# A change to a kernel

A Trainium2 kernel in raw Bass. Each change is traced through the code before it is run; then its result is given, and at the end why.

## The inputs

The reference program's inputs, by name, type and shape:

~~~text
x: float32 [4, 512, 256]
fside_16xSxS_0: float32 [16, 512, 512]
cond_64: float32 [4, 64]
mask_BxS_bk0: bool [4, 512]
mask_BxS_bf1: bool [4, 512]
L0_cond_g_in: float32 [256]
L0_cond_null_attn_bias: float32 [16]
L0_cond_Wq: float32 [256, 1024]
L0_cond_Wkv: float32 [256, 128]
L0_cond_Wo: float32 [1024, 256]
L0_cond_g_out: float32 [256]
L0_ffn_weight: float32 [256, 256]
L1_cond_g_norm: float32 [256]
L1_cond_Wq: float32 [256, 1024]
L1_cond_Wkv: float32 [256, 128]
L1_cond_q_scale: float32 [64]
L1_cond_k_scale: float32 [64]
L1_cond_null_attn_bias: float32 [16]
L1_cond_w0: float32 [1, 256]
L1_cond_b0: float32 [256]
L1_cond_g0: float32 [256]
L1_cond_w1: float32 [256, 256]
L1_cond_b1: float32 [256]
L1_cond_g1: float32 [256]
L1_cond_w2: float32 [256, 16]
L1_cond_b2: float32 [16]
L1_cond_Wout: float32 [1024, 256]
L1_cond_g_out: float32 [256]
L1_ffn_w_router: float32 [256, 8]
L1_ffn_w1: float32 [8, 256, 1024]
L1_ffn_w2: float32 [8, 1024, 256]
L1_ffn_bias: float32 [1, 1, 256]
L2_cond_wt: float32 [8, 256]
L2_cond_wg: float32 [8, 64]
L2_cond_w_gate: float32 [8, 256, 128]
L2_cond_w_up: float32 [8, 256, 128]
L2_cond_w_down: float32 [8, 128, 256]
L2_cond_sw_gate: float32 [256, 256]
L2_cond_sw_up: float32 [256, 256]
L2_cond_sw_down: float32 [256, 256]
L2_ffn_Wr: float32 [256, 8]
L2_ffn_W1: float32 [8, 256, 1024]
L2_ffn_W2: float32 [8, 1024, 256]
L3_cond_g_norm: float32 [256]
L3_cond_Wq: float32 [256, 1024]
L3_cond_Wkv: float32 [256, 128]
L3_cond_q_scale: float32 [64]
L3_cond_k_scale: float32 [64]
L3_cond_null_attn_bias: float32 [16]
L3_cond_w0: float32 [1, 256]
L3_cond_b0: float32 [256]
L3_cond_g0: float32 [256]
L3_cond_w1: float32 [256, 256]
L3_cond_b1: float32 [256]
L3_cond_g1: float32 [256]
L3_cond_w2: float32 [256, 16]
L3_cond_b2: float32 [16]
L3_cond_Wout: float32 [1024, 256]
L3_cond_g_out: float32 [256]
L3_ffn_gate_w: float32 [8, 256]
L3_ffn_w1: float32 [8, 256, 512]
L3_ffn_w2: float32 [8, 512, 256]
L3_ffn_w3: float32 [8, 256, 512]
~~~

## The kernel

This version passes the check below. Parts that the changes do not touch are left out, as marked.

~~~python
from contextlib import ExitStack, contextmanager
import concourse.bass as bass
from concourse import mybir
F32 = mybir.dt.float32
BF16 = mybir.dt.bfloat16
I32 = mybir.dt.int32
U8 = mybir.dt.uint8
ALU = mybir.AluOpType
ACT = mybir.ActivationFunctionType
AX = mybir.AxisListType
ds = bass.ds
P = 128
B, S, D = 4, 512, 256
T = B * S
NT = T // P
QT = S // P
KD = D // P
H, DH = 16, 64
# ... lines 19 to 23 left out
class Memory:
# ... lines 25 to 31 left out
        for semaphore in Memory.cleared:
# ... lines 33 to 36 left out
    def sb(self, name, shape, dt=F32):
        return self.stack.enter_context(self.nc.sbuf_tensor(f"{self.prefix}_{name}", shape, dt))
    def ps(self, name, shape, dt=F32):
        return self.stack.enter_context(self.nc.psum_tensor(f"{self.prefix}_{name}", shape, dt))
    def sem(self, name):
        self.semaphores.append(self.nc.alloc_semaphore(name=f"{self.prefix}_{name}"))
        return self.semaphores[-1]
    def start_at_one(self, *semaphores):
        for semaphore in semaphores:
# ... lines 46 to 49 left out
        semaphore, value = kept.get(name) or (self.nc.alloc_semaphore(name=name), 0)
# ... lines 51 to 62 left out
def inverse_root(pool, c, value, op, constant, summed, n, ready):
    pool.tensor_scalar(value, value, constant, None, op).then_inc(summed, 1)
    pool.wait_ge(summed, n)
    pool.tensor_tensor(value, value, c.minus_half[0:value.shape[0], 0:1].to_broadcast(list(value.shape)), ALU.pow).then_inc(ready, 1)
# ... lines 67 to 69 left out
def make_constants(nc, c, x):
    with ExitStack() as stack:
        m = Memory(nc, stack, "const")
        filled = m.sem("filled")
        done = m.sem("done")
# ... lines 75 to 79 left out
        def _(pool):
            pool.memset(c.ident[:], 0.0).then_inc(filled, 1)
            pool.memset(c.before[:], 1.0).then_inc(filled, 1)
            pool.memset(c.ones_b[:], 1.0).then_inc(done, 1)
# ... lines 84 to 91 left out
def relative_bias(nc, c, layers):
    with ExitStack() as stack:
        m = Memory(nc, stack, "rel")
        J = range(len(layers))
# ... lines 96 to 105 left out
        o_ps = [h_ps[j][0:H, 0:S // D, :].rearrange("p t d -> p (t d)") for j in J]
        loaded = [m.sem(f"loaded{j}") for j in J]
        rev_stored = [m.sem(f"rev_stored{j}") for j in J]
        names = "dist_made link mv_ready rooting rstd_ready pre_ready act_ready t_ready t_copied h_ready o_ready row_ready".split()
        (dist_made, link_s, mv_ready, rooting, rstd_ready, pre_ready, act_ready, t_ready, t_copied, h_ready, o_ready, row_ready) = (m.sem(x) for x in names)
        block = stack.enter_context(nc.Block())
        N = len(layers)
        @block.sync
        def _(sp):
# ... lines 115 to 120 left out
            for j, (_, rev) in enumerate(layers):
                sp.wait_ge(row_ready, N + j + 1)
# ... lines 123 to 126 left out
        def _(pool):
            pool.iota(dist_i[:], pattern=[[-P, QT]], base=S - 1, channel_multiplier=-1).then_inc(dist_made, 1)
            for n in range(2):
                for j in J:
                    pool.wait_ge(mv_ready, QT * (N * n + j + 1))
                    inverse_root(pool, c, mv[j][:, :, 1], ALU.add, EPS, rooting, N * n + j + 1, rstd_ready)
        @block.vector
        def _(dve):
# ... lines 135 to 146 left out
            def normalise(n, j, g):
                dve.wait_ge(rstd_ready, N * n + j + 1)
                for t in range(QT):
                    nc.vector.tensor_scalar(hid[j][:, t, :], hid[j][:, t, :], mv[j][:, t, 0:1], mv[j][:, t, 1:2],
                                            ALU.subtract, ALU.mult).then_inc(link_s, 1)
                linked[0] += QT
                dve.wait_ge(link_s, linked[0])
                nc.vector.tensor_tensor(hid[j][:], hid[j][:], g[:].unsqueeze(1).to_broadcast([P, QT, D]), ALU.mult).then_inc(pre_ready, 1)
            def copy_turned(n, j):
                dve.wait_ge(t_ready, N * n + j + 1)
# ... lines 157 to 160 left out
            for j in J:
                nc.vector.memset(out_row[j][:, S:REV], NEG).then_inc(row_ready, 1)
            for j in J:
                dve.wait_ge(loaded[j], 16 * 8)
                for t in range(QT):
                    nc.vector.scalar_tensor_tensor(out=hid[j][:, t, :], in0=w0[j][:], scalar=dist[:, t:t + 1], in1=b0[j][:],
                                                   op0=ALU.mult, op1=ALU.add).then_inc(link_s, 1)
# ... lines 168 to 183 left out
            for j in J:
                dve.wait_ge(o_ready, j + 1)
                nc.vector.tensor_scalar(out_row[j][:, 0:S], o_ps[j], b2[j][:, 0:1], None, ALU.add).then_inc(row_ready, 1)
        @block.scalar
        def _(a):
            for n in range(2):
                for j in J:
                    a.wait_ge(pre_ready, N * n + j + 1)
# ... lines 192 to 195 left out
        def _(pe):
            for n in range(2):
                for j in J:
                    pe.wait_ge(act_ready, N * n + j + 1)
# ... lines 200 to 205 left out
                for j in J:
                    pe.wait_ge(t_copied, KD * (N * n + j + 1))
# ... lines 208 to 219 left out
def attention_inputs(nc, c, l, w, cond, mask, stack, block):
# ... lines 221 to 238 left out
    q_ps = [m.ps(f"q_ps{n}", [P, 2, S]) for n in range(2)]
    qt_ps = m.ps("qt_ps", [P, HP, P])
    names = "loaded cleared link xn_ready xt_ready xt_copied kv_ready kv_read kdup_ready kt_ready kt_copied wn_ready".split()
    (loaded, cleared, link_s, xn_ready, xt_ready, xt_copied, kv_ready, kv_read, kdup_ready, kt_ready, kt_copied, wn_ready) = (m.sem(s) for s in names)
    names = "mv_ready rooting rstd_ready null_summed null_floored null_root k_summed k_floored k_root q_summed q_floored q_root".split()
    (mv_ready, rooting, rstd_ready, null_summed, null_floored, null_root, k_summed, k_floored, k_root, q_summed, q_floored, q_root) = (m.sem(s) for s in names)
    names = "q_ready q_copied q_squared q_kept qt_ready qt_copied_a qt_copied_v nsn_scaled nsn_ready".split()
    (q_ready, q_copied, q_squared, q_kept, qt_ready, qt_copied_a, qt_copied_v, nsn_scaled, nsn_ready) = (m.sem(s) for s in names)
# ... lines 247 to 249 left out
    def _(sp):
# ... lines 251 to 255 left out
        sp.dma_start(wkv[:, :, 0:2 * DH], w["Wkv"].rearrange("(k p) n -> p k n", p=P)).then_inc(loaded, 16)
        sp.dma_start(wq[:], w["Wq"].rearrange("(k p) n -> p k n", p=P)).then_inc(loaded, 16)
        for n in range(2):
            sp.dma_start(mask_w[DH * n:DH * n + 1, :], mask.rearrange("b s -> (b s)").rearrange("(a n) -> a n", a=1)).then_inc(loaded, 16)
        sp.dma_start(null_bias[:], row(w["null_attn_bias"])).then_inc(loaded, 16)
    def nulls_of(b, n):
        return c.nsn[:, b, n, :]
    @block.gpsimd
    def _(pool):
        pool.memset(c.kmask[:], 0.0).then_inc(cleared, 1)
        for b in range(B):
            pool.wait_ge(mv_ready, QT * (b + 1))
            inverse_root(pool, c, mv[:, b, :, 1], ALU.add, EPS, rooting, b + 1, rstd_ready)
# ... lines 269 to 272 left out
        for b in range(B):
            if cosine:
                for j in range(QT):
# ... lines 276 to 283 left out
                    pool.tensor_tensor(nulls_of(b, j), nulls_of(b, j), qn[:, t, :], ALU.mult).then_inc(nsn_scaled, 1)
                    pool.wait_ge(nsn_scaled, t + 1)
                    pool.tensor_tensor(nulls_of(b, j), nulls_of(b, j), null_bias[:], ALU.subtract).then_inc(nsn_ready, 1)
            else:
                pool.wait_ge(kv_read, 3 * (b + 1))
                for j in range(QT):
                    pool.tensor_tensor(nulls_of(b, j), nulls_of(b, j), null_bias[:], ALU.subtract).then_inc(nsn_ready, 1)
        pool.wait_ge(nsn_ready, NT)
    @block.vector
    def _(dve):
# ... lines 294 to 298 left out
        def null_and_mask():
            dve.wait_ge(loaded, 16 * n_loads)
            if cosine:
                nc.vector.tensor_tensor(nsq[:], null_k[:], null_k[:], ALU.mult).then_inc(link_s, 1)
                nc.vector.scalar_tensor_tensor(out=ks[:], in0=qs[:], scalar=8.0, in1=ks[:], op0=ALU.mult, op1=ALU.mult).then_inc(link_s, 1)
                linked[0] += 2
                dve.wait_ge(link_s, linked[0])
                nc.vector.tensor_reduce(nn[:], nsq[:], AX.X, ALU.add).then_inc(null_summed, 1)
            dve.wait_ge(cleared, 1)
            for n in range(2):
                at = slice(DH * n, DH * n + 1)
                link(nc.vector.tensor_scalar(c.kmask[at, :, :], mask_u[at, :].rearrange("a (b s) -> a b s", b=B), 1.0, -NEG,
                                             ALU.subtract, ALU.mult))
            if cosine:
                dve.wait_ge(null_root, 1)
                link(nc.vector.scalar_tensor_tensor(out=null_k[:], in0=null_k[:], scalar=nn[:, 0:1], in1=ks[:], op0=ALU.mult, op1=ALU.mult))
            flat = wq[:].rearrange("p k (h d) -> p (k h) d", d=DH)
            pair = null_k[:].unsqueeze(1).to_broadcast([P, H, DH])
            for k in range(KD):
                link(nc.vector.scalar_tensor_tensor(out=sq[k][:], in0=flat[:, H * k:H * (k + 1), :], scalar=-1.0 if cosine else -DH ** -0.5, in1=pair,
                                                    op0=ALU.mult, op1=ALU.mult))
                nc.vector.tensor_reduce(wkv[:, k, 2 * DH:], sq[k][:], AX.X, ALU.add).then_inc(wn_ready, 1)
# ... lines 321 to 329 left out
        def normalise(b):
            dve.wait_ge(rstd_ready, b + 1)
            for t in range(QT):
                nc.vector.tensor_scalar(xn[:, QT * b + t, :], c.x[:, QT * b + t, :], mv[:, b, t, 0:1], mv[:, b, t, 1:2],
                                        ALU.subtract, ALU.mult).then_inc(xn_ready, 1)
        def square_keys(b):
            dve.wait_ge(kv_read, 3 * (b + 1))
            link(nc.vector.tensor_tensor(ksq[:], kf[:, b, :, :], kf[:, b, :, :], ALU.mult))
            nc.vector.tensor_reduce(kn[:, b, :], ksq[:], AX.X, ALU.add).then_inc(k_summed, 1)
            dve.wait_ge(k_summed, b + 1)
        def keys(b):
            dve.wait_ge(kv_read, 3 * (b + 1))
            if cosine:
                dve.wait_ge(k_root, b + 1)
                link(nc.vector.tensor_tensor(kf[:, b, :, :], kf[:, b, :, :], kn[:, b, :].unsqueeze(2).to_broadcast([P, QT, DH]), ALU.mult))
            if b >= 2:
                dve.wait_ge(kt_ready, b - 1)
            for n in range(2):
                if cosine:
                    nc.vector.tensor_tensor(kdup[b % 2][:, :, n, :], kf[:, b, :, :], ks[:].unsqueeze(1).to_broadcast([P, QT, DH]), ALU.mult).then_inc(kdup_ready, 1)
                else:
                    nc.vector.tensor_scalar(kdup[b % 2][:, :, n, :], kf[:, b, :, :], DH ** -0.5, None, ALU.mult).then_inc(kdup_ready, 1)
        def sum_q(t):
            dve.wait_ge(q_squared, t + 1)
            nc.vector.tensor_reduce(qn[:, t, :], sq[t % 2][:], AX.X, ALU.add).then_inc(q_summed, 1)
        def keep_q(t):
            dve.wait_ge(q_copied, t + 1)
            dve.wait_ge(q_root, t + 1)
            nc.vector.tensor_tensor(q_sb[t % 4][:], q_sb[t % 4][:], qn[:, t, :].unsqueeze(2).to_broadcast([P, H, DH]), ALU.mult).then_inc(q_kept, 1)
        def take_qt(n):
            b, i = wide_q[n]
            dve.wait_ge(q_ready, n + 1)
            nc.vector.tensor_copy(c.qt[:, i, S * b:S * (b + 1)], q_ps[n // 2 % 2][:, n % 2, :]).then_inc(qt_copied_v, 1)
        statistics(0)
        statistics(1)
        normalise(0)
        statistics(2)
        statistics(3)
        normalise(1)
        null_and_mask()
        for b in range(B):
            if cosine:
                for j in range(QT):
# ... lines 373 to 378 left out
                    if j == 2:
                        keys(b)
                        if b + 2 < B:
                            normalise(b + 2)
            else:
                for i in range(HP):
                    if i == 4:
                        keys(b)
                        if b + 2 < B:
                            normalise(b + 2)
# ... lines 389 to 395 left out
    def _(a):
        def take_xt(b):
            a.wait_ge(xt_ready, b + 1)
            for k in range(KD):
                nc.scalar.activation(c.xt[:, k, S * b:S * (b + 1)], x_ps[:, k, :], ACT.Copy, scale=g[:, k:k + 1]).then_inc(xt_copied, 1)
        def take_kv(b):
            a.wait_ge(kv_ready, b + 1)
            kv = x_ps[:].rearrange("p k s -> p (k s)").rearrange("p (k s) -> p k s", k=KD)[:, :, 0:2 * NULLS].rearrange("p k (t n) -> p k t n", n=NULLS)
            nc.scalar.activation(kf[:, b, :, :].rearrange("p (k t) d -> p k t d", k=KD), kv[:, :, :, 0:DH], ACT.Copy).then_inc(kv_read, 1)
            nc.scalar.activation(c.v[:, QT * b:QT * (b + 1), :].rearrange("p (k t) d -> p k t d", k=KD), kv[:, :, :, DH:2 * DH], ACT.Copy).then_inc(kv_read, 1)
            nc.scalar.activation(c.nsn[:, b, :, :].rearrange("p (k t) d -> p k t d", k=KD), kv[:, :, :, 2 * DH:], ACT.Copy).then_inc(kv_read, 1)
        def take_kt(b):
            a.wait_ge(kt_ready, b + 1)
            nc.scalar.activation(c.kt[:, b, :], x_ps[:, 0, :], ACT.Copy).then_inc(kt_copied, 1)
        def take_q(t):
# ... lines 411 to 414 left out
            nc.scalar.activation(q_sb[t % 4][:].rearrange("p h d -> p (h d)"), flat, ACT.Copy).then_inc(q_copied, 1)
# ... lines 416 to 420 left out
        def turned_q(t):
            a.wait_ge(qt_ready, t + 1)
            nc.scalar.activation(c.qt[:, :, P * t:P * (t + 1)], qt_ps[:], ACT.Copy).then_inc(qt_copied_a, 1)
        def take_qt(n):
            b, i = wide_q[n]
            a.wait_ge(q_ready, n + 1)
            nc.scalar.activation(c.qt[:, i, S * b:S * (b + 1)], q_ps[n // 2 % 2][:, n % 2, :], ACT.Copy).then_inc(qt_copied_a, 1)
# ... lines 428 to 458 left out
    def _(pe):
        def turn_x(b):
# ... lines 461 to 463 left out
            for k in range(KD):
                for t in range(QT):
                    last = nc.tensor.transpose(x_ps[:, k, t * P:(t + 1) * P], xn[:, QT * b + t, k * P:(k + 1) * P], c.ident[:])
            last.then_inc(xt_ready, 1)
        def project_kv(b):
# ... lines 469 to 471 left out
            for t in range(QT):
                tok = slice(S * b + t * P, S * b + (t + 1) * P)
                for k in range(KD):
                    last = nc.tensor.matmul(x_ps[:, t // 2, NULLS * (t % 2):NULLS * (t % 2 + 1)], c.xt[:, k, tok], wkv[:, k, :], start=(k == 0), stop=(k == KD - 1))
            last.then_inc(kv_ready, 1)
        def turn_k(b):
# ... lines 478 to 481 left out
            for t in range(QT):
                last = nc.tensor.transpose(x_ps[:, 0, t * P:(t + 1) * P], kdup[b % 2][:, t, :, :].rearrange("p n d -> p (n d)"), c.ident[:])
            last.then_inc(kt_ready, 1)
        def project_q(t):
# ... lines 486 to 488 left out
            for n in range(2):
                for k in range(KD):
                    last = nc.tensor.matmul(q_ps[t % 2][:, n, :], c.xt[:, k, P * t:P * (t + 1)], wq[:, k, S * n:S * (n + 1)], start=(k == 0), stop=(k == KD - 1))
            last.then_inc(q_ready, 1)
        def turn_q(t):
            pe.wait_ge(q_kept, t + 1)
            if t:
                pe.wait_ge(qt_copied_a, t)
            for i in range(HP):
                last = nc.tensor.transpose(qt_ps[:, i, :], q_sb[t % 4][:, 2 * i:2 * i + 2, :].rearrange("p h d -> p (h d)"), c.ident[:])
            last.then_inc(qt_ready, 1)
        def project_qt(n):
            b, i = wide_q[n]
            if n >= 4:
                pe.wait_ge(qt_copied_v if n % 2 else qt_copied_a, n // 2 - 1)
            for k in range(KD):
                last = nc.tensor.matmul(q_ps[n // 2 % 2][:, n % 2, :], wq[:, k, P * i:P * (i + 1)], c.xt[:, k, S * b:S * (b + 1)], start=(k == 0), stop=(k == KD - 1))
            last.then_inc(q_ready, 1)
        pe.wait_ge(loaded, 16 * n_loads)
        turn_x(0)
        for b in range(B):
            pe.wait_ge(xt_copied, KD * (b + 1))
            if cosine:
                for j in range(QT):
                    t = QT * b + j
                    project_q(t)
                    if j == 0:
                        project_kv(b)
                    if j == 2 and b + 1 < B:
                        turn_x(b + 1)
                    if j == 3:
                        turn_k(b)
                    if t >= 2:
                        turn_q(t - 2)
            else:
                for i in range(HP):
                    project_qt(HP * b + i)
                    if i == 1:
                        project_kv(b)
                    if i == 4 and b + 1 < B:
                        turn_x(b + 1)
                    if i == 7:
                        turn_k(b)
        if cosine:
            for t in (NT - 2, NT - 1):
                turn_q(t)
def rounds(engine, n, one):
    one(0, True, False)
    with engine.Fori(1, n - 1) as i:
        one(i, False, False)
    one(n - 1, False, True)
def counted(engine, value):
    return value if isinstance(value, int) else engine.to_reg(value)
def attention(nc, c, l, bias_of, causal_select):
    cosine = l != 0
    ORDER = (0, 3, 1, 2)
# ... lines 545 to 572 stand in the diff
            return bias[i % 2][hh][:, P * (QT - 1 - q):S] if cosine else bias[i % 2][hh][q][:]
# ... lines 574 to 583 stand in the diff
        def _(sp):
            if cosine:
                sp.wait_ge(c.bands_stored, 32)
            for i in range(HP):
                if i >= 2:
                    sp.wait_ge(s_read, 2 * ROUND * (i - 1))
                if cosine:
                    for hh in range(2):
                        sp.dma_start(bias[i % 2][hh][:], bias_of(i, hh)).then_inc(bias_loaded[i % 2][0], 16)
                else:
                    for q in ORDER:
                        for hh in range(2):
                            sp.dma_start(bias[i % 2][hh][q][:], bias_of(i, hh, q)).then_inc(bias_loaded[i % 2][q], 16)
        @block.gpsimd
        def _(pool):
            def select(i, q):
                if causal_select:
                    pool.wait_ge(bias_loaded[i % 2][q], 32 * (i // 2 + 1))
                    for hh in range(2):
# ... lines 603 to 625 stand in the diff
                i, q, b = steps[p]
                n = P * (q + 1)
                if p % B == 0:
                    if causal_select:
                        dve.wait_ge(bias_ready, 2 * (p // B + 1))
                    elif p % ROUND == 0:
                        dve.wait_ge(bias_loaded[i % 2][0], 32 * (i // 2 + 1))
# ... lines 633 to 667 stand in the diff
                i, q, b = steps[p]
                n = P * (q + 1)
# ... lines 670 to 701 stand in the diff
                i, q, b = steps[p]
                n = P * (q + 1)
# ... lines 704 to 734 stand in the diff
                if b == 0 and p:
                    pe.wait_ge(out_ready, p // B)
                for kb in range(q + 1):
                    for hh in range(2):
                        last = nc.tensor.matmul(o_ps[DH * hh:DH * (hh + 1), b, :], c.v[:, QT * b + kb, :],
                                                pt[p % 4][:, P * ((q + 1) * hh + kb):P * ((q + 1) * hh + kb + 1)], start=(kb == 0), stop=(kb == q))
                last.then_inc(pv_done, 1)
            scores(0)
            scores(1)
# ... lines 744 to 755 stand in the diff
    g = m.sb("g", [P, D])
    null_v = m.sb("null_v", [P, 1])
    null_cols = m.sb("null_cols", [P, HP, H])
    null_w = m.sb("null_w", [H, D])
    pn_t = m.sb("pn_t", [H, 2, S])
    yn = m.sb("yn", [P, 2, QT, D])
    stats, mv = m.sb("stats", [P, QT, 6]), m.sb("mv", [P, QT, 2])
    y_ps = [m.ps(f"y_ps{n}", [P, QT, D]) for n in range(2)]
    two_banks = m.ps("two_banks", [P, KD, S])
    pn_ps, nw_ps = two_banks[:, 0, :], two_banks[:, 1, 0:D]
    loaded, cleared, cols_ready, nw_ready, nw_copied = (m.sem(x) for x in ("loaded", "cleared", "cols_ready", "nw_ready", "nw_copied"))
    pn_ready, pn_copied, y_ready, yn_ready, h_ready, link_s = (m.sem(x) for x in ("pn_ready", "pn_copied", "y_ready", "yn_ready", "h_ready", "link"))
    mv_ready, rooting, rstd_ready = m.sem("mv_ready"), m.sem("rooting"), m.sem("rstd_ready")
    @block.sync
    def _(sp):
        sp.dma_start(wo[:], w_out.rearrange("(c p) n -> p c n", p=P)).then_inc(loaded, 16)
        sp.dma_start(g[:], row(g_out)).then_inc(loaded, 16)
        for n in range(2):
            sp.dma_start(null_v[DH * n:DH * (n + 1), :], cond[1:2, :].rearrange("a d -> d a")).then_inc(loaded, 16)
        for dst, src, semaphore in later:
            sp.dma_start(dst, src).then_inc(semaphore, 16)
    @block.gpsimd
    def _(pool):
        pool.memset(null_cols[:], 0.0).then_inc(cleared, 1)
        pool.wait_ge(loaded, 64)
        for b in range(B):
            pool.wait_ge(mv_ready, QT * (b + 1))
            inverse_root(pool, c, mv[:, :, 1], ALU.add, EPS, rooting, b + 1, rstd_ready)
            pool.wait_ge(yn_ready, QT * (b + 1))
            pool.tensor_tensor(c.h[:, QT * b:QT * (b + 1), :], yn[:, b % 2, :, :], g[:].unsqueeze(1).to_broadcast([P, QT, D]),
                               ALU.mult).then_inc(h_ready, 1)
        pool.wait_ge(h_ready, B)
    @block.scalar
    def _(a):
        a.wait_ge(nw_ready, 1)
        nc.scalar.activation(null_w[:], nw_ps[0:H, :], ACT.Copy).then_inc(nw_copied, 1)
        for b in range(B):
            a.wait_ge(pn_ready, b + 1)
            if b >= 2:
                a.wait_ge(y_ready, b - 1)
            nc.scalar.activation(pn_t[:, b % 2, :], pn_ps[0:H, :], ACT.Copy).then_inc(pn_copied, 1)
    @block.vector
    def _(dve):
        linked = [0]
        def link(ins):
            linked[0] += 1
            ins.then_inc(link_s, 1)
            dve.wait_ge(link_s, linked[0])
        dve.wait_ge(loaded, 64)
        dve.wait_ge(cleared, 1)
        flat = null_cols[:].rearrange("p c h -> p (c h)")
        for n in range(2):
            rows = slice(DH * n, DH * (n + 1))
            nc.vector.tensor_copy(flat[rows, n:n + (H + 2) * (HP - 1) + 1:H + 2], null_v[rows, :].to_broadcast([DH, HP])).then_inc(cols_ready, 1)
        for b in range(B):
# ... lines 811 to 820 left out
            for t in range(QT):
                nc.vector.tensor_scalar(yn[:, b % 2, t, :], y_ps[b % 2][:, t, :], mv[:, t, 0:1], mv[:, t, 1:2],
                                        ALU.subtract, ALU.mult).then_inc(yn_ready, 1)
    @block.tensor
    def _(pe):
# ... lines 826 to 830 left out
        for b in range(B):
            if b >= 1:
                pe.wait_ge(pn_copied, b)
            for q in range(QT):
                last = nc.tensor.transpose(pn_ps[0:H, P * q:P * (q + 1)], c.p_null[:, b, q, :], c.ident[:])
# ... lines 836 to 841 left out
            for q in range(QT):
                for p in range(HP):
                    nc.tensor.matmul(y_ps[b % 2][:, q, :], c.out_t[:, p, S * b + P * q:S * b + P * (q + 1)], wo[:, p, :],
# ... lines 845 to 848 left out
class TernaryLinear:
    def __init__(self, nc, c, weight, stack):
# ... lines 851 to 853 left out
        self.part, self.scale = m.sb("part", [P, 1]), m.sb("scale", [P, 1])
        self.h_t = m.sb("h_t", [P, 2, KD, S])
        self.s_ps = m.ps("s_ps", [P, 1])
        names = "loaded part_ready sum_ready w_ready wt_ready wt_copied ht_ready ht_copied y_ready x_ready link".split()
        (self.loaded, self.part_ready, self.sum_ready, self.w_ready, self.wt_ready, self.wt_copied, self.ht_ready, self.ht_copied,
         self.y_ready, self.x_ready, self.link_s) = (m.sem(x) for x in names)
    def prepare(self, block):
        nc, c, w, part, scale = self.nc, self.c, self.w, self.part, self.scale
# ... lines 862 to 866 left out
        def _(dve):
# ... lines 868 to 873 left out
            nc.vector.tensor_reduce(part[:], w[:], AX.XY, ALU.add, apply_absolute_value=True).then_inc(self.part_ready, 1)
            dve.wait_ge(self.sum_ready, 1)
            link(nc.vector.tensor_scalar(scale[:], self.s_ps[:], 1.0 / (D * D), EPS, ALU.mult, ALU.max))
            link(nc.vector.reciprocal(part[:], scale[:]))
            link(nc.vector.tensor_scalar(w[:], w[:], part[:, 0:1], ROUND, ALU.mult, ALU.add))
            link(nc.vector.tensor_scalar(w[:], w[:], ROUND, -1.0, ALU.subtract, ALU.max))
            nc.vector.tensor_scalar(w[:], w[:], 1.0, None, ALU.min).then_inc(self.w_ready, 1)
        @block.tensor
        def _(pe):
            pe.wait_ge(self.part_ready, 1)
            nc.tensor.matmul(self.s_ps[:], c.ones_f[:], part[:], start=True, stop=True).then_inc(self.sum_ready, 1)
    def apply(self, block, h_ready, h_ps, y_ps, y_read):
        nc, c, w, w_t, h_t = self.nc, self.c, self.w, self.w_t, self.h_t
        @block.vector
        def _(dve):
            for b in range(B):
                dve.wait_ge(self.y_ready, b + 1)
                nc.vector.scalar_tensor_tensor(out=c.x[:, QT * b:QT * (b + 1), :], in0=y_ps[b % 2][:], scalar=self.scale[:, 0:1],
                                               in1=c.x[:, QT * b:QT * (b + 1), :], op0=ALU.mult, op1=ALU.add).then_inc(self.x_ready, 1)
            dve.wait_ge(self.x_ready, B)
        @block.scalar
        def _(a):
            a.wait_ge(self.wt_ready, 1)
            for k in range(KD):
                nc.scalar.activation(w_t[:, k, :], h_ps[:, k, 0:D], ACT.Copy).then_inc(self.wt_copied, 1)
            for b in range(B):
# ... lines 900 to 902 left out
                for k in range(KD):
                    nc.scalar.activation(h_t[:, b % 2, k, :], h_ps[:, k, :], ACT.Copy).then_inc(self.ht_copied, 1)
        @block.tensor
        def _(pe):
            pe.wait_ge(self.w_ready, 1)
            for k in range(KD):
                for o in range(KD):
                    last = nc.tensor.transpose(h_ps[:, k, P * o:P * (o + 1)], w[:, o, P * k:P * (k + 1)], c.ident[:])
            last.then_inc(self.wt_ready, 1)
            pe.wait_ge(self.wt_copied, KD)
            for b in range(B):
# ... lines 914 to 916 left out
                for k in range(KD):
                    for t in range(QT):
                        last = nc.tensor.transpose(h_ps[:, k, P * t:P * (t + 1)], c.h[:, QT * b + t, P * k:P * (k + 1)], c.ident[:])
# ... lines 920 to 932 left out
def shared(nc, stack):
    c = Shared()
    m = Memory(nc, stack, "all")
    c.ident, c.ones_f, c.minus_half = m.sb("ident", [P, P]), m.sb("ones_f", [P, P]), m.sb("minus_half", [P, 1])
    c.before, c.ones_b = m.sb("before", [P, P], BF16), m.sb("ones_b", [P, P], BF16)
# ... lines 938 to 940 left out
    c.x_loaded, c.bands_stored, c.rows_cleared = m.sem("x_loaded"), m.sem("bands_stored"), m.sem("rows_cleared")
    return c
def attention_memory(nc, stack, c, l):
    m = Memory(nc, stack, f"mem{l}")
    c.kt = m.sb("kt", [P, B, S])
    c.v = m.sb("v", [P, NT, DH])
    c.kmask = m.sb("kmask", [P, B, S], BF16)
    c.nsn, c.p_null = m.sb("nsn", [P, B, QT, H]), m.sb("p_null", [P, B, QT, H])
    c.qt = m.sb("qt", [P, HP, T])
    c.out_t = c.qt
def band_bias(band):
    def bias_of(i, hh):
        return band[i * 2 + hh, :, :]
# ... lines 954 to 960 left out
def route(nc, c, mx, src, w_router, sorted_rows, r, ahead, stack, block, after=None, beside=None, cond=None, w_cond=None):
# ... lines 962 to 964 left out
    g_t, wg_t = m.sb("g_t", [DH, B]), m.sb("wg_t", [DH, E])
# ... lines 966 to 979 left out
    x_ps = [m.ps(f"x_ps{n}", [P, S]) for n in range(2)]
    l_ps, r_ps = m.ps("l_ps", [P, NT, E]), m.ps("r_ps", [P, NT + 1, E])
    w_ps = r_ps[:, 0:KD, :]
    names = "loaded iota_ready iota_f wt_ready wr_ready xt_ready xt_copied logits_ready lg_ready exp_ready sel_ready rank_ready pos_ready link".split()
    (loaded, iota_ready, iota_f, wt_ready, wr_ready, xt_ready, xt_copied, logits_ready, lg_ready, exp_ready, sel_ready, rank_ready,
     pos_ready, link_s) = (m.sem(x) for x in names)
# ... lines 986 to 996 left out
        for dst, weight, semaphore in ahead:
# ... lines 998 to 1016 left out
    def _(a):
        if mx.by_rows:
            a.wait_ge(wt_ready, 1)
            nc.scalar.activation(wr[:], w_ps, ACT.Copy).then_inc(wr_ready, 1)
        for b in range(B):
            for k in range(KD):
                a.wait_ge(xt_ready, KD * b + k + 1)
                nc.scalar.activation(c.xt[:, k, S * b:S * (b + 1)], x_ps[k][:], ACT.Copy).then_inc(xt_copied, 1)
        a.wait_ge(lg_ready, 1)
        nc.scalar.activation(ex[:], ex[:], ACT.Exp, scale=mx.temperature).then_inc(exp_ready, 1)
# ... lines 1027 to 1029 left out
    def _(pe):
        if mx.by_rows:
            pe.wait_ge(loaded, 16 * n_loads)
            for k in range(KD):
                last = nc.tensor.transpose(w_ps[:, k, :], wr_rows[:, P * k:P * (k + 1)], c.ident[0:E, 0:E])
            last.then_inc(wt_ready, 1)
        for b in range(B + 1):
            if b < B:
                if after is not None:
                    pe.wait_ge(after[0], after[1] * QT * (b + 1))
                for k in range(KD):
                    if b >= 1:
                        pe.wait_ge(xt_copied, KD * (b - 1) + k + 1)
                    for t in range(QT):
                        last = nc.tensor.transpose(x_ps[k][:, P * t:P * (t + 1)], src[:, QT * b + t, P * k:P * (k + 1)], c.ident[:])
                    last.then_inc(xt_ready, 1)
            if b >= 1:
# ... lines 1047 to 1051 left out
                for t in range(QT * (b - 1), QT * b):
# ... lines 1053 to 1055 left out
                    if cond is not None:
                        last = nc.tensor.matmul(l_ps[:, t, :], g_t[:, b - 1:b].to_broadcast([DH, P]), wg_t[:], start=False, stop=True)
# ... lines 1058 to 1066 left out
    def _(dve):
# ... lines 1068 to 1091 left out
        if mx.top == 2:
            V.tensor_tensor(sel[:, 0:NT, :], hot[0][:], hot[1][:], ALU.add).then_inc(sel_ready, 1)
# ... lines 1094 to 1140 left out
class CapacityWeights:
    def __init__(self, nc, stack, mx, w1, w2):
# ... lines 1143 to 1145 left out
        self.w1_loaded, self.w2_loaded = ([m.sem(f"{x}_loaded{n}") for n in range(2)] for x in ("w1", "w2"))
# ... lines 1147 to 1150 left out
def experts_by_capacity(nc, c, mx, cw, sorted_rows, expert_rows, r, func, bias=None):
# ... lines 1152 to 1154 left out
    with ExitStack() as stack:
# ... lines 1156 to 1163 left out
        xs_loaded = [m.sem(f"xs_loaded{n}") for n in range(2)]
        bias_sb = m.sb("bias", [P, D]) if bias is not None else None
        names = "xt_ready xt_copied h_ready hid_ready y_ready y_copied bias_loaded prepared".split()
        (xt_ready, xt_copied, h_ready, hid_ready, y_ready, y_copied, bias_loaded, prepared) = (m.sem(x) for x in names)
# ... lines 1168 to 1175 left out
        def _(sp):
# ... lines 1177 to 1180 left out
            if bias is not None:
                sp.dma_start(bias_sb[:], row(bias.rearrange("a b d -> (a b d)"))).then_inc(bias_loaded, 16)
# ... lines 1183 to 1192 left out
        def _(pool):
            for rows in r.rows:
                pool.memset(rows[:], 0.0).then_inc(prepared, 1)
            if bias is not None:
                pool.wait_ge(bias_loaded, 16)
                pool.tensor_tensor(c.x[:], c.x[:], bias_sb[:].unsqueeze(1).to_broadcast([P, NT, D]), ALU.add).then_inc(prepared, 1)
            if r.rows:
                pool.wait_ge(prepared, len(r.rows) + (bias is not None))
# ... lines 1201 to 1209 left out
        def _(pe):
            def turn(i, n):
                pe.wait_ge(xs_loaded[n], i * 16 + 16)
                for k in range(KD):
                    pe.wait_ge(xt_copied, i * (2 * KD) + KD * n + 1)
                    for t in range(CT):
                        last = nc.tensor.transpose(x_ps[k][:, P * t:P * (t + 1)], xs[n][:, t, P * k:P * (k + 1)], c.ident[:])
                    last.then_inc(xt_ready, 1)
# ... lines 1218 to 1280 left out
class TileWeights:
    def __init__(self, nc, stack, mx, weights):
# ... lines 1283 to 1287 left out
        self.loaded = m.sem("loaded")
        self.loads = [(t[:], w.rearrange("e (k p) f -> p (e k) f", p=P), self.loaded)
                      for t, w in zip((self.wa, self.wb, self.wd), weights)]
def experts_by_tile(nc, c, mx, tw, sorted_rows, expert_rows, r):
    F = mx.hidden
    FC = F // P
    G = 4
    wa, wb, wd = tw.wa, tw.wb, tw.wd
    with ExitStack() as stack:
# ... lines 1297 to 1309 left out
        xs_loaded = [m.sem(f"xs_loaded{n}") for n in range(G)]
# ... lines 1311 to 1313 left out
        (xt_ready, xt_copied, ab_ready, act_ready, lin_ready, hid_ready, ht_ready, ht_copied, y_ready, y_copied) = (m.sem(x) for x in names)
# ... lines 1315 to 1318 left out
        def _(sp):
# ... lines 1320 to 1323 left out
            with sp.Fori(0, R - 1) as i:
                for n in range(G):
                    turned = sp.to_reg(i * G + n + 1)
                    sp.wait_ge(xt_ready, 1)
                    sp.wait_ge(xt_ready, turned)
# ... lines 1329 to 1382 left out
        def _(a):
            def one(i, first, last):
                for n in range(G + (2 if last else 0)):
                    if n < G:
# ... lines 1387 to 1391 left out
                        nc.scalar.activation(act[n % 2][:], a_ps[n % 2][:, 0:F], ACT.Copy if mx.gate else ACT.Silu).then_inc(act_ready, 1)
                    if n < G + 1 and not (first and n < 1):
# ... lines 1394 to 1397 left out
                        nc.scalar.activation(hid_t[v % 2][:], t_ps[:], ACT.Copy).then_inc(ht_copied, 1)
                    if not (first and n < 2):
# ... lines 1400 to 1403 left out
                        nc.scalar.activation(ys[v % G][:], y_ps[v % 2][:], ACT.Copy).then_inc(y_copied, 1)
            rounds(a, R, one)
        @block.vector
        def _(dve):
# ... lines 1408 to 1412 left out
            def one(i, first, last):
                for n in range(G):
                    if n + 1 < G or not last:
                        take_x(i, n + 1, first)
                    if n < G:
# ... lines 1418 to 1426 left out
                        nc.vector.tensor_tensor(hid[n % 2][:], (lin if mx.gate else act)[n % 2][:], b_ps[n % 2][:, 0:F], ALU.mult).then_inc(hid_ready, 1)
            take_x(0, 0, True)
            rounds(dve, R, one)
def combine(nc, c, mx, expert_rows, r, start, dst, stack, block, rows=None):
# ... lines 1431 to 1433 left out
    cleared, added = m.sem("cleared"), m.sem("added")
    G = 4
# ... lines 1436 to 1446 left out
    def _(dve):
        if clear:
            nc.vector.memset(rows[0][:, NT // 2:, :], 0.0).then_inc(cleared, 1)
        for t in range(NT):
            if t % G == 0:
                dve.wait_ge(got[t // G][0], got[t // G][1] + 16 * G * mx.top)
            for k in range(mx.top):
                nc.vector.scalar_tensor_tensor(out=dst[:, t, :], in0=rows[k][:, t, :], scalar=r.weight[k][:, t:t + 1],
                                               in1=(start if k == 0 else dst)[:, t, :], op0=ALU.mult,
                                               op1=ALU.add).then_inc(added, 1)
                dve.wait_ge(added, mx.top * t + k + 1)
    return added, mx.top
class SharedExpert:
    def __init__(self, nc, c, w_gate, w_up, w_down, stack):
# ... lines 1461 to 1469 left out
        (self.loaded, self.gu_ready, self.act_ready, self.lin_ready, self.hid_ready, self.ht_ready, self.ht_copied, self.y_ready,
         self.h_ready) = (m.sem(x) for x in names)
# ... lines 1472 to 1501 left out
    def scalar(self, a):
        nc = self.nc
        for t in range(NT + 2):
            if t < NT:
# ... lines 1506 to 1508 left out
                nc.scalar.activation(self.act[t % 2][:], self.gu_ps[t % 2][:, 0, :], ACT.Copy).then_inc(self.act_ready, 1)
            if 1 <= t <= NT:
# ... lines 1511 to 1513 left out
                nc.scalar.activation(self.hid_t[(t - 1) % 2][:], self.t_ps[:], ACT.Copy).then_inc(self.ht_copied, 1)
    def vector(self, dve):
        nc = self.nc
        for t in range(NT + 2):
            if t < NT:
# ... lines 1519 to 1527 left out
                nc.vector.tensor_tensor(self.hid[n][:], self.lin[n][:], self.gu_ps[n][:, 1, :], ALU.mult).then_inc(self.hid_ready, 1)
# ... lines 1529 to 1538 left out
def clear_rows(nc, c, rows):
    with ExitStack() as stack:
        m = Memory(nc, stack, "clr")
        zeroed = m.sem("zeroed")
# ... lines 1543 to 1557 left out
def build(nc, d, out):
# ... lines 1559 to 1569 left out
    with ExitStack() as stack:
# ... lines 1571 to 1631 left out
        with ExitStack() as inner:
# ... lines 1633 to 1637 left out
            with stage(nc) as (stack, block):
                added, per_tile = combine(nc, c, f3, done, r, c.x, c.x, stack, block)
                out_stored = Memory(nc, stack, "end").sem("out_stored")
# ... lines 1641 to 1663 left out
~~~

## The check

Each version is built for the chip and then run in the instruction-level simulator with its race detector on. The run must end, and the outputs must be finite and agree with the reference within bounds. A version can fail by a data race, a semaphore race, a deadlock, NaN or inf, wrong values, a read of memory that it has not written, or a refusal by the build. The simulator fills memory that was never written with NaN and refuses most reads of bytes that still belong to an earlier tile.

## Change 1, to the kernel above

~~~diff
--- before.py
+++ after.py
@@ -545,28 +545,23 @@
     NG = HP * QT
     NP = NG * B
     ROUND = QT * B
-    LAG = 3
+    N = S + 1
     with ExitStack() as stack:
         m = Memory(nc, stack, f"att{l}")
         if cosine:
             bias = [[m.sb(f"bias{n}{hh}", [P, S]) for hh in range(2)] for n in range(2)]
         else:
             bias = [[[m.sb(f"bias{n}{hh}{q}", [P, P * (q + 1)]) for q in range(QT)] for hh in range(2)] for n in range(2)]
-        sc = [c.h[:, QT * n:QT * (n + 1), :].rearrange("p t d -> p (t d)").rearrange("p (h s) -> p h s", h=2) for n in range(4)]
-        pr = [m.sb(f"pr{n}", [P, 2, S]) for n in range(3)]
+        sc = [c.h[:].rearrange("p t d -> p (t d)")[:, 2 * N * n:2 * N * (n + 1)].rearrange("p (h s) -> p h s", h=2) for n in range(3)]
+        pr = [m.sb(f"pr{n}", [P, 2, N]) for n in range(4)]
         pt = [m.sb(f"pt{n}", [P, 2 * S]) for n in range(4)]
         nmax, rsum, rinv = (m.sb(x, [P, B, QT, H]) for x in ("nmax", "rsum", "rinv"))
-        rexp = m.sb("rexp", [P, B, 2, DH])
-        rb_sb = m.sb("rb_sb", [P, B, P])
-        s_ps = [[m.ps(f"s_ps{n}{hh}", [P, S]) for hh in range(2)] for n in range(2)]
-        pt_ps = m.ps("pt_ps", [P, 2, 2 * QT, DH])
+        s_ps = [m.ps(f"s_ps{n}", [P, S]) for n in range(3)]
+        pt_ps = [m.ps(f"pt_ps{n}", [P, 2, 2 * QT, DH]) for n in range(2)]
         o_ps = m.ps("o_ps", [P, B, P])
-        rb_ps = m.ps("rb_ps", [P, B, P])
         bias_loaded = [[m.sem(f"bias_loaded{n}{q}") for q in range(1 if cosine else QT)] for n in range(2)]
-        names = ("bias_ready s_ready s_read p_ready pt_ready pt_copied pv_done null_less null_ready sum_ready rinv_ready rexp_ready "
-                 "rb_ready rb_copied out_ready null_out").split()
-        (bias_ready, s_ready, s_read, p_ready, pt_ready, pt_copied, pv_done, null_less, null_ready, sum_ready, rinv_ready, rexp_ready,
-         rb_ready, rb_copied, out_ready, null_out) = (m.sem(x) for x in names)
+        names = "bias_ready s_ready s_read null_in p_ready rinv_ready p_norm null_out pt_ready pt_copied pv_done out_ready".split()
+        (bias_ready, s_ready, s_read, null_in, p_ready, rinv_ready, p_norm, null_out, pt_ready, pt_copied, pv_done, out_ready) = (m.sem(x) for x in names)
         block = stack.enter_context(nc.Block())
         steps = [(i, q, b) for i in range(HP) for q in ORDER for b in range(B)]
         def bias_ap(i, q, hh):
@@ -574,10 +569,10 @@
         def turned(p):
             blocks = 2 * (steps[p][1] + 1)
             return (pt[p % 4][:, 0:P * blocks].rearrange("p (c n s) -> p c n s", n=2, s=DH),
-                    pt_ps[:, :, 0:blocks, :].rearrange("p n c s -> p c n s"))
-        def group_ap(tile, G):
-            i, q, _ = steps[B * G]
-            return tile[:, :, q, 2 * i:2 * i + 2]
+                    pt_ps[p % 2][:, :, 0:blocks, :].rearrange("p n c s -> p c n s"))
+        def pair_ap(tile, p):
+            i, q, b = steps[p]
+            return tile[:, b, q, 2 * i:2 * i + 2]
         def taken_by_vector(p):
             return steps[p][1] == 0 or p % 2 == 1
         @block.sync
@@ -603,23 +598,31 @@
                         diag = bias[i % 2][hh][q][:, P * q:P * (q + 1)]
                         pool.affine_select(out=diag, in_=diag, compare_op=ALU.is_ge, fill=NEG, base=0,
                                            pattern=[[-1, P]], channel_multiplier=1).then_inc(bias_ready, 1)
+            def null_scores(p):
+                n = P * (steps[p][1] + 1)
+                if p >= 3:
+                    pool.wait_ge(p_ready, 2 * (p - 2))
+                pool.tensor_copy(sc[p % 3][:, :, n], pair_ap(c.nsn, p)).then_inc(null_in, 1)
+            def normalise(p):
+                i, q, b = steps[p]
+                n = P * (q + 1)
+                pool.wait_ge(rinv_ready, p + 1)
+                for hh in range(2):
+                    h = 2 * i + hh
+                    pool.tensor_scalar(pr[p % 4][:, hh, 0:n], pr[p % 4][:, hh, 0:n], rinv[:, b, q, h:h + 1], None, ALU.mult).then_inc(p_norm, 1)
+                pool.tensor_tensor(pair_ap(c.p_null, p), pr[p % 4][:, :, n], pair_ap(rinv, p), ALU.mult).then_inc(null_out, 1)
             for q in ORDER[0:2]:
                 select(0, q)
-            for G in range(NG):
-                if G + 2 < NG:
-                    i, q, _ = steps[B * (G + 2)]
+            null_scores(0)
+            for p in range(NP + 1):
+                if p % B == 0 and p // B + 2 < NG:
+                    i, q, _ = steps[p + 2 * B]
                     select(i, q)
-                pool.wait_ge(s_read, 2 * B * (G + 1))
-                pool.tensor_tensor(group_ap(c.p_null, G), group_ap(nmax, G), group_ap(c.nsn, G), ALU.subtract).then_inc(null_less, 1)
-                pool.wait_ge(null_ready, G + 1)
-                pool.wait_ge(p_ready, 2 * B * (G + 1))
-                pool.tensor_tensor(group_ap(rsum, G), group_ap(rsum, G), group_ap(c.p_null, G), ALU.add).then_inc(sum_ready, 1)
-                pool.wait_ge(rinv_ready, G + 1)
-                if G:
-                    pool.wait_ge(rb_ready, G)
-                pool.tensor_copy(rexp[:], group_ap(rinv, G).unsqueeze(3).to_broadcast([P, B, 2, DH])).then_inc(rexp_ready, 1)
-                pool.tensor_tensor(group_ap(c.p_null, G), group_ap(c.p_null, G), group_ap(rinv, G), ALU.mult).then_inc(null_out, 1)
-            pool.wait_ge(null_out, NG)
+                if p + 1 < NP:
+                    null_scores(p + 1)
+                if p >= 1:
+                    normalise(p - 1)
+            pool.wait_ge(null_out, NP)
         @block.vector
         def _(dve):
             def largest(p):
@@ -633,35 +636,26 @@
                 for hh in range(2):
                     h = 2 * i + hh
                     dve.wait_ge(s_ready, 2 * p + hh + 1)
-                    if p >= 4:
-                        dve.wait_ge(p_ready, 2 * (p - 4) + hh + 1)
-                    nc.vector.tensor_tensor_reduce(sc[p % 4][:, hh, 0:n], s_ps[p % 2][hh][:, 0:n], bias_ap(i, q, hh), -1.0, c.nsn[:, b, q, h:h + 1],
+                    if p >= 3:
+                        dve.wait_ge(p_ready, 2 * (p - 3) + hh + 1)
+                    nc.vector.tensor_tensor_reduce(sc[p % 3][:, hh, 0:n], s_ps[(2 * p + hh) % 3][:, 0:n], bias_ap(i, q, hh), -1.0, c.nsn[:, b, q, h:h + 1],
                                                    ALU.add, ALU.min, nmax[:, b, q, h:h + 1]).then_inc(s_read, 1)
+            def invert(p):
+                dve.wait_ge(p_ready, 2 * (p + 1))
+                nc.vector.reciprocal(pair_ap(rinv, p), pair_ap(rsum, p)).then_inc(rinv_ready, 1)
             def take_pt(p):
                 dve.wait_ge(pt_ready, 2 * (p + 1))
                 if p >= 4:
                     dve.wait_ge(pv_done, p - 3)
                 nc.vector.tensor_copy(*turned(p)).then_inc(pt_copied, 1)
-            def invert(G):
-                dve.wait_ge(sum_ready, G + 1)
-                nc.vector.reciprocal(group_ap(rinv, G), group_ap(rsum, G)).then_inc(rinv_ready, 1)
-            def put_out(G):
-                i, q, _ = steps[B * G]
-                dve.wait_ge(rb_copied, G + 1)
-                dve.wait_ge(pv_done, B * (G + 1))
-                nc.vector.tensor_tensor(c.out_t[:, i, :].rearrange("p (b q s) -> p b q s", b=B, q=QT)[:, :, q, :],
-                                        o_ps[:], rb_sb[:], ALU.mult).then_inc(out_ready, 1)
             largest(0)
-            for p in range(NP + 4):
+            for p in range(NP + 3):
+                if 1 <= p <= NP:
+                    invert(p - 1)
                 if p + 1 < NP:
                     largest(p + 1)
-                if 1 <= p <= NP and taken_by_vector(p - 1):
-                    take_pt(p - 1)
-                if p % B == 0 and p:
-                    invert(p // B - 1)
-                if p % B == 2 and p > B:
-                    put_out(p // B - 1)
-            dve.wait_ge(out_ready, NG)
+                if p >= 3 and taken_by_vector(p - 3):
+                    take_pt(p - 3)
         @block.scalar
         def _(a):
             def exponentials(p):
@@ -670,32 +664,30 @@
                 for hh in range(2):
                     h = 2 * i + hh
                     a.wait_ge(s_read, 2 * p + hh + 1)
-                    if p >= 3 and hh == 0:
-                        a.wait_ge(pt_ready, 2 * (p - 2))
-                    nc.scalar.activation(pr[p % 3][:, hh, 0:n], sc[p % 4][:, hh, 0:n], ACT.Exp, scale=-1.0, bias=nmax[:, b, q, h:h + 1],
+                    if hh == 0:
+                        a.wait_ge(null_in, p + 1)
+                        if p >= 4:
+                            a.wait_ge(pt_ready, 2 * (p - 3))
+                            a.wait_ge(null_out, p - 3)
+                    nc.scalar.activation(pr[p % 4][:, hh, 0:n + 1], sc[p % 3][:, hh, 0:n + 1], ACT.Exp, scale=-1.0, bias=nmax[:, b, q, h:h + 1],
                                          accum_out=rsum[:, b, q, h:h + 1]).then_inc(p_ready, 1)
-            def null_keys(G):
-                a.wait_ge(null_less, G + 1)
-                nc.scalar.activation(group_ap(c.p_null, G), group_ap(c.p_null, G), ACT.Exp).then_inc(null_ready, 1)
             def take_pt(p):
                 a.wait_ge(pt_ready, 2 * (p + 1))
                 if p >= 4:
                     a.wait_ge(pv_done, p - 3)
                 nc.scalar.activation(*turned(p), ACT.Copy).then_inc(pt_copied, 1)
-            def take_rb(G):
-                a.wait_ge(rb_ready, G + 1)
-                if G:
-                    a.wait_ge(out_ready, G)
-                nc.scalar.activation(rb_sb[:], rb_ps[:], ACT.Copy).then_inc(rb_copied, 1)
+            def put_out(G):
+                i, q, _ = steps[B * G]
+                a.wait_ge(pv_done, B * (G + 1))
+                nc.scalar.activation(c.out_t[:, i, :].rearrange("p (b q s) -> p b q s", b=B, q=QT)[:, :, q, :], o_ps[:], ACT.Copy).then_inc(out_ready, 1)
             for p in range(NP + 4):
                 if p < NP:
                     exponentials(p)
-                if p < NP and p % B == B - 1:
-                    null_keys(p // B)
-                if 1 <= p <= NP and not taken_by_vector(p - 1):
-                    take_pt(p - 1)
-                if p % B == 2 and p > B:
-                    take_rb(p // B - 1)
+                if 3 <= p < NP + 3 and not taken_by_vector(p - 3):
+                    take_pt(p - 3)
+                if p % B == 3 and p > B:
+                    put_out(p // B - 1)
+            a.wait_ge(out_ready, NG)
         @block.tensor
         def _(pe):
             def scores(p):
@@ -704,31 +696,26 @@
                 tok = slice(S * b + P * q, S * b + P * (q + 1))
                 for hh in range(2):
                     d = slice(DH * hh, DH * (hh + 1))
-                    if p >= 2:
-                        pe.wait_ge(s_read, 2 * (p - 2) + hh + 1)
-                    nc.tensor.matmul(s_ps[p % 2][hh][:, 0:n], c.ones_b[d, :], c.kmask[d, b, 0:n], start=True, stop=False)
+                    k = 2 * p + hh
+                    if k >= 3:
+                        pe.wait_ge(s_read, k - 2)
+                    nc.tensor.matmul(s_ps[k % 3][:, 0:n], c.ones_b[d, :], c.kmask[d, b, 0:n], start=True, stop=False)
                 for hh in range(2):
                     d = slice(DH * hh, DH * (hh + 1))
-                    nc.tensor.matmul(s_ps[p % 2][hh][:, 0:n], c.qt[d, i, tok], c.kt[d, b, 0:n], start=False, stop=True).then_inc(s_ready, 1)
+                    k = 2 * p + hh
+                    nc.tensor.matmul(s_ps[k % 3][:, 0:n], c.qt[d, i, tok], c.kt[d, b, 0:n], start=False, stop=True).then_inc(s_ready, 1)
             def turn(p):
                 q = steps[p][1]
-                if p:
-                    pe.wait_ge(pt_copied, p)
+                if p >= 2:
+                    pe.wait_ge(pt_copied, p - 1)
                 for hh in range(2):
-                    pe.wait_ge(p_ready, 2 * p + hh + 1)
+                    pe.wait_ge(p_norm, 2 * p + hh + 1)
                     for kb in range(q + 1):
                         for n in range(2):
                             d = slice(DH * n, DH * (n + 1))
-                            last = nc.tensor.transpose(pt_ps[:, n, (q + 1) * hh + kb, :], pr[p % 3][d, hh, P * kb:P * (kb + 1)], c.ident[d, d])
+                            last = nc.tensor.transpose(pt_ps[p % 2][:, n, (q + 1) * hh + kb, :], pr[p % 4][d, hh, P * kb:P * (kb + 1)], c.ident[d, d])
                             if hh == 1 and kb == q:
                                 last.then_inc(pt_ready, 1)
-            def turn_sums(G):
-                pe.wait_ge(rexp_ready, G + 1)
-                if G:
-                    pe.wait_ge(rb_copied, G)
-                for b in range(B):
-                    last = nc.tensor.transpose(rb_ps[:, b, :], rexp[:, b, :, :].rearrange("p n d -> p (n d)"), c.ident[:])
-                last.then_inc(rb_ready, 1)
             def values(p):
                 _, q, b = steps[p]
                 pe.wait_ge(pt_copied, p + 1)
@@ -744,12 +731,10 @@
             for p in range(NP + 4):
                 if p + 2 < NP:
                     scores(p + 2)
-                if p < NP:
-                    turn(p)
-                if p % B == 1 and p > B:
-                    turn_sums(p // B - 1)
-                if LAG <= p < NP + LAG:
-                    values(p - LAG)
+                if 2 <= p < NP + 2:
+                    turn(p - 2)
+                if p >= 4:
+                    values(p - 4)
 def attention_output(nc, c, l, w_out, g_out, cond, later, stack, block):
     m = Memory(nc, stack, f"out{l}")
     wo = m.sb("wo", [P, HP, D])
~~~

### Trace

1. The hunks in order.
- Allocation: `sc` goes from 4 slots to 3 of width 2*513 inside `c.h`; `pr` from 3 slots to 4 of width 513; `s_ps` becomes three banks indexed by 2p+hh; `pt_ps` becomes two tiles; `rb_ps`, `rexp`, `rb_sb` go. `null_in` and `p_norm` are new semaphores.
- `turned` picks `pt_ps[p % 2]`; `pair_ap` replaces `group_ap`.
- Pool: `null_scores(p)` writes column n of `sc`; `normalise(p)` scales `pr` and writes `c.p_null`.
- Vector: `largest` uses three slots, `invert` runs per step, `take_pt(p-3)`, no `put_out`.
- Scalar: the exponential covers n+1 columns, then `take_pt(p-3)` and `put_out`.
- Tensor: `scores` over three banks, `turn(p-2)` over two `pt_ps` slots, `values(p-4)`.

2. Does everything fit? `c.h` holds NT*D = 16*256 = 4096 floats per partition, and three slots take 3*2*513 = 3078. PSUM: `s_ps` 3 banks; each `pt_ps` is 2*8*64 = 1024 floats, 2 banks, so 4; `o_ps` 4*128 = 512 floats, 1 bank. That makes 8, the number the Trainium skill's PSUM page gives. In SBUF, counting the tensors' own sizes alone, `pr` grows from 12288 to 16416 bytes and 4096 bytes leave with `rexp` and `rb_sb`, a net growth of 32 bytes in those sizes; the total cannot be formed here.

3. Is a score bank overwritten too early? `scores` has `k = 2 * p + hh` and `pe.wait_ge(s_read, k - 2)`. For k=3 (bank 0) it waits for 1, which is the read of k=0. For k=9 it waits for 7, the read of k=6. Only the vector engine increments `s_read`, in order of k. Reuse by the other row tile is therefore behind the reader as well.

4. Can the null column collide? `null_scores(p)` writes `sc[p % 3][:, :, n]` after `p_ready >= 2 * (p - 2)`, so exponentials(p-3) are complete. `largest(p)` writes 0:n only, and waits for `2 * (p - 3) + hh + 1`. Exponentials(p) wait for `null_in >= p + 1` and for `s_read`. At p=3: the pool waits for 2, the vector engine for 1 and then 2. A wider `largest(p+3)` over the old column n comes after the exponential that consumed it. The operands are SBUF on the pool, so none is in PSUM.

5. Is `pr` protected? Exponentials(p) at p=4 wait for `pt_ready >= 2` and `null_out >= 1`. `turn` increments `pt_ready` once for each n at the last block, twice per turn, so 2 means turn(0) is complete. `null_out` 1 means column n was read. `normalise(p)` waits for `rinv_ready`, after both exponentials. `turn(p)` waits for `p_norm >= 2p+hh+1`. This chain holds.

6. Does the arithmetic keep its meaning? `sc` holds the negated score and `nsn` the negated null score; the exponential with scale -1 and bias `nmax` gives the null weight in column n, and `accum_out` sums n+1 terms. `pair_ap(rinv, p)` then scales column n. The values turned are already normalised, so `put_out` is a plain copy.

7. Is there a cycle? ACT at p=7 runs exponentials(7), take_pt(4), then `put_out(0)` waiting for `pv_done >= 4`. PE at p=7 runs scores(9), needing `s_read >= 17`, that is largest(8) hh=0 in vector trip 7, whose waits need exponentials(6). Then turn(5) and values(3). values(4) in PE trip 8 waits for `out_ready >= 1`, which follows. The last trip NP+3 gives `put_out(NG-1)`, and the vector range NP+3 reaches take_pt(NP-1). No cycle appears.

8. What orders the reuse of `pt_ps`? `turn(p)` has `if p >= 2: pe.wait_ge(pt_copied, p - 1)`, and `pt_copied` is incremented in both `take_pt` functions: by the vector engine where `steps[p][1] == 0 or p % 2 == 1`, else by the scalar engine. Formerly `turn(p)` waited for p, so at most one copy was outstanding and the count named it.
Take turn(6). ORDER starts 0, 3: steps 0 to 3 have q=0 (vector), step 4 is scalar, step 5 is vector, step 6 is scalar. turn(6) writes `pt_ps[0]`, last read by take_pt(4). It waits for `pt_copied >= 5`. The count 5 is reached by copies 0 to 4, or by copies 0 to 3 together with copy 5.

9. Can copy 5 finish before copy 4? turn(5) waits only for `pt_copied >= 4`, which copies 0 to 3 supply, so turn(5) can complete with copy 4 pending. The vector engine reaches take_pt(5) in trip 8, after `invert(7)` (`p_ready >= 16`) and `largest(9)`. The scalar engine issues take_pt(4) in trip 7, after exponentials(7), which are exactly the increments that make `p_ready` 16. So `invert(7)` establishes only that exponentials(7) are done; take_pt(4) comes after them.
largest(9) needs scores(9), from PE trip 7, ahead of turn(5), and `p_ready >= 14`. take_pt(5) adds `pt_ready >= 12` and `pv_done >= 2`. None of these follows take_pt(4).

10. Does another wait of turn(6) close it? scores(10), before it in PE trip 8, needs `s_read >= 19`, largest(9) hh=0. values(3), in trip 7, needs `pt_copied >= 4`. `p_norm >= 13` needs the pool and `rinv_ready >= 7`, that is exponentials(6), before take_pt(4). Nothing does. So the wait for 5 can be met by either engine's increment, and turn(6) may write bank space that the scalar engine is still reading.

11. The readers' wait on `pt_copied` shares the fault: values(4) waits for `pt_copied >= 5`, which copy 5 can supply while copy 4 is pending, though its wait for `out_ready >= 1`, which comes from `put_out(0)` behind take_pt(4), still holds it. The same holds for 5 against 6 and onward. Steps 0 to 3 are all on the vector queue and count correctly.

12. Weighing. Space, the other semaphores, the null column and progress all close. The open fault is `pt_copied`, raised by two engines whose increments lost their mutual order once two `pt_ps` slots existed. The unordered increments exist on every schedule; the overwritten PSUM data is the consequence, possible by timing. The forecast is a semaphore race on `pt_copied`, with a data race on `pt_ps` as the nearest alternative report.

Verdict before the run: it fails with a semaphore race (chance of passing: 6 in 100).

### Result

The version failed with a semaphore race.

~~~text
SemaphoreRace: DVE (I-1971) increments semaphore 176:att0_pt_copied from 5 to 6 and is not ordered after PE (I-4415)'s wait for it >= 5, which can be met by Activation (I-3226) (incremented it to 5) and also by this update: on hardware the wait may pass after either.
~~~

## Trying a fix

Steps 8 to 11 found this: PE's wait for `att0_pt_copied` >= 5 is met by Activation's copy 4 (to 5) or DVE's copy 5 (5 to 6). A repair must count each `pt_ps` slot separately; values(4) needs the same.

~~~diff
--- before.py
+++ after.py
@@ -561,6 +561,7 @@
         o_ps = m.ps("o_ps", [P, B, P])
         bias_loaded = [[m.sem(f"bias_loaded{n}{q}") for q in range(1 if cosine else QT)] for n in range(2)]
-        names = "bias_ready s_ready s_read null_in p_ready rinv_ready p_norm null_out pt_ready pt_copied pv_done out_ready".split()
-        (bias_ready, s_ready, s_read, null_in, p_ready, rinv_ready, p_norm, null_out, pt_ready, pt_copied, pv_done, out_ready) = (m.sem(x) for x in names)
+        pt_copied = [m.sem(f"pt_copied{n}") for n in range(2)]
+        names = "bias_ready s_ready s_read null_in p_ready rinv_ready p_norm null_out pt_ready pv_done out_ready".split()
+        (bias_ready, s_ready, s_read, null_in, p_ready, rinv_ready, p_norm, null_out, pt_ready, pv_done, out_ready) = (m.sem(x) for x in names)
         block = stack.enter_context(nc.Block())
         steps = [(i, q, b) for i in range(HP) for q in ORDER for b in range(B)]
@@ -648,5 +649,5 @@
                 if p >= 4:
                     dve.wait_ge(pv_done, p - 3)
-                nc.vector.tensor_copy(*turned(p)).then_inc(pt_copied, 1)
+                nc.vector.tensor_copy(*turned(p)).then_inc(pt_copied[p % 2], 1)
             largest(0)
             for p in range(NP + 3):
@@ -676,5 +677,5 @@
                 if p >= 4:
                     a.wait_ge(pv_done, p - 3)
-                nc.scalar.activation(*turned(p), ACT.Copy).then_inc(pt_copied, 1)
+                nc.scalar.activation(*turned(p), ACT.Copy).then_inc(pt_copied[p % 2], 1)
             def put_out(G):
                 i, q, _ = steps[B * G]
@@ -708,5 +709,5 @@
                 q = steps[p][1]
                 if p >= 2:
-                    pe.wait_ge(pt_copied, p - 1)
+                    pe.wait_ge(pt_copied[p % 2], p // 2)
                 for hh in range(2):
                     pe.wait_ge(p_norm, 2 * p + hh + 1)
@@ -719,5 +720,5 @@
             def values(p):
                 _, q, b = steps[p]
-                pe.wait_ge(pt_copied, p + 1)
+                pe.wait_ge(pt_copied[p % 2], p // 2 + 1)
                 if b == 0 and p:
                     pe.wait_ge(out_ready, p // B)
~~~

Within a slot, copy p follows turn(p) through `pt_ready`, and turn(p) has waited for copy p-2, so the two engines' increments stand in order. turn(6) needs 3 on slot 0: copies 0, 2, 4. values(4) needs 3 too; copy 6 comes after that count. The new risk is a wrong count, and one semaphore more, against the several that the change removed. A second fault hidden until now is possible, though the other counters have one incrementing engine each. Chance of passing: 87 in 100.

The patched version passed the check.

The pass confirms in the simulator that a count per `pt_ps` slot removes the race and uncovers no second fault; no chip run was made. The patch cures: both slots and the overlap of the two copying engines stay, at one semaphore more. The even count still has two incrementing engines, serialised by `turn`. The slot count is one repair and not the only one: a count per copying engine would also separate the increments. `values` has to name a slot because `pt_copied` is now a list, but `values(4)` is already behind copy 4 once `turn(6)`, ahead of it on PE's queue, has waited for 3 on slot 0; the wait in `values` decides only in the last two trips, where no `turn` runs.

## Why change 1 failed

The rule behind the message: an increment that a wait does not count, but that can meet it in place of one that it does count, has to be ordered after that wait, or after the increments that it does count. Before the change, `pe.wait_ge(pt_copied, p)` ahead of each turn into the single `pt_ps` kept the copies serial.

On a chip. If copy 5 lands first, PE may overwrite `pt_ps[0]` while Activation reads it, which the Trainium skill's PSUM page calls a collision.

The trace in hindsight. The cause was reached: steps 8 to 10 decided it, and hold.

Step 11 is false in "The same holds for 5 against 6 and onward". Before `turn(7)` and `values(5)` wait for 6, `scores(11)` has waited for `s_read` 21, made by `largest(10)` in vector trip 9, after `take_pt(5)` on the same queue in trip 8. Copy 5 is therefore already counted. While `scores` still runs ahead, the exposed pairs are a pending scalar copy against the next vector copy, such as 4 against 5 and 6 against 7. In the last trips no `scores` is left to wait, and a pending vector copy can be exposed to the next scalar copy too: `turn(NP - 3)` can count copy NP-4 while copy NP-5 is pending.

The pass of the patched version settles, in the simulator, the doubts over the null column and deadlock; the trace had left the SBUF total open.

To carry over. When more than one engine raises a counter, check for each wait on it whether a later increment can supply the count while an earlier one is pending; a second buffer slot can remove the wait that kept them in order. Before calling it a fault, follow the other waits on the same queues, for each pair separately.
